# A change to a kernel

A Trainium2 kernel in raw Bass. Each change is traced through the code before it is run; then its result is given, and at the end why.

## The inputs

From the reference program:

~~~python
kernel_name = 'mk_gnn_preln_d2_gnn_r8_8cc54d'
~~~

The reference program's inputs, by name, type and shape:

~~~text
x: float32 [12500, 64]
src: int32 [212500]
dst: int32 [212500]
edge_attr_64: float32 [212500, 64]
L0_gnn_W1: float32 [64, 128]
L0_gnn_b1: float32 [128]
L0_gnn_W2: float32 [128, 64]
L0_gnn_b2: float32 [64]
L0_gnn_bn_gamma: float32 [64]
L0_gnn_bn_beta: float32 [64]
L1_gnn_W1: float32 [64, 64]
L1_gnn_b1: float32 [64]
L1_gnn_W2: float32 [64, 64]
L1_gnn_b2: float32 [64]
L1_gnn_ln_w: float32 [1]
L1_gnn_ln_b: float32 [1]
~~~

## The kernel

This version passes the check below. Parts that the changes do not touch are left out, as marked.

~~~python
from contextlib import ExitStack
import concourse.bass as bass
from concourse import mybir
ALU = mybir.AluOpType
ACT = mybir.ActivationFunctionType
F32 = mybir.dt.float32
I32 = mybir.dt.int32
F16 = mybir.dt.float16
BF16 = mybir.dt.bfloat16
FP8 = mybir.dt.float8e4
X = mybir.AxisListType.X
ds = bass.ds
P = 128
F = 64
FE = F + 1
HID = 128
PN = 125
W = 96
NT = 10
SUB = 5
NSUB = PN // SUB
XC = 3 * F + 2
AP_STEP = 4
NSLOT = 4
NEDGE = 2
NS = 2
NOH = 4
NA = 4
NBANK = 3
TURN_GAP = 2.6
DENSE = (54, 69, 69)
RED = 2
MARGIN = 1024
LAG = 125
SCALE = 16.0
EPS = 1e-05
MAGIC = 12582912.0
GW = 0.8
NCH = 4
JH = 4
TG = 7
PIECE = 20
EARLY = 150
def make_plan(k, D, built, groups, with_gather, at0, J, reach):
    LEAD = NSUB + 6 if k == 0 else 2
# ... lines 46 to 51 left out
    else:
        old = [w for w in range(D) if w not in built]
        n_b = 0
        for q in range(D):
# ... lines 56 to 58 left out
            else:
                seq.append(("loaded", old.pop(0)))
        assert not old and n_b == len(built)
    b = at0["b"]
    for q, (kind, w) in enumerate(seq):
        last = None
        if kind == "built":
            for i in range(NSUB):
                if k == 0:
                    t = q * NSUB + i + 0.1
                else:
                    t = start[q] - 3 * NSUB + 2 + i * (3 * NSUB - 11) / NSUB
                pe.append((t, "bld", b))
                act.append((t + 0.2, "evict", (b, q, i)))
                dve.append((t - 3.3, "oh", b))
                b += 1
                last = t
            sp.append((last + 1.5, "keep", q))
        else:
            sp.append((start[q] - 3 * NSUB + 0.7, "fetch", q))
        for i in range(NSUB):
            pe.append((start[q] + i + 0.3, "app", (q, i)))
        end = start[q] + NSUB - 0.5
        dve.append((end + 1.5, "fold_v", q))
    use = []
    first = 9 if k == 0 else 90
    for n, g in enumerate(groups):
        t = first + n * (total - first - 3) / len(groups)
        pe.append((t, "grp", n))
        dve.append((t - 5.6, "S", n))
        if k == 0:
            sp.append((t - 12.5, "edges", n))
            dve.append((t - 5.2, "rest1", n))
            dve.append((t - 4.2, "rest2", n))
        dve.append((t + 2.4, "fold_q", n))
        use.append((t + 4.6, "grp", n))
    for q in range(D):
        use.append((start[q] + NSUB + 3.7, "win", q))
    use.sort()
    turn, added, t = {}, [], -100.0
    for u, (due, kind, v) in enumerate(use):
        t = max(due, t + TURN_GAP)
        turn[kind, v] = u
        pe.append((t, "turn", u))
        dve.append((t + 2.1, "add", u))
        added.append(t + 2.1)
    done = []
    for c in range(J // JH):
        lo, hi = c * JH * PN, (c + 1) * JH * PN
        last = 0
        for u, (due, kind, v) in enumerate(use):
            a, b = (seq[v][1] * PN, (seq[v][1] + 1) * PN) if kind == "win" else reach(groups[v])
            if a < hi and b > lo:
                last = u
# ... lines 113 to 115 left out
    if k == 0:
        for i, (u, c) in enumerate(done):
            t = max(added[u] + 0.5, t + (9 if i + 1 < len(done) else 3))
            pe.append((t, "hid", i))
            act.append((t + 2.0, "relu", i))
# ... lines 121 to 128 left out
    else:
        for i, (u, c) in enumerate(done):
            t = max(added[u] + 0.5, t + (12 if i + 1 < len(done) else 4))
            pe.append((t, "node", i))
            dve.append((t + 3.0, "conv", i))
# ... lines 134 to 145 left out
    if k == 1:
        for q in range(NCH):
            j0, j1 = q * J // NCH, (q + 1) * J // NCH
            s = max(stores[i] for i, (u, c) in enumerate(done) if c * JH < j1 and (c + 1) * JH > j0)
            sp.append((max(total, s) + 0.3 + 0.1 * q, "xload", q))
        for q in range(3):
            sp.append((start[D - 4 + q] + NSUB + 1.0, "fetch2", q))
# ... lines 153 to 167 left out
    return dict(D=D, seq=seq, built=built, groups=groups, gats=gats, gat_of={n: i for i, n in enumerate(gats)},
                use=[(kind, v) for _, kind, v in use], turn=turn, pe=pe, act=act, dve=dve, sp=sp, done=done, early=cutpos, **at0)
def kernel_body(nc, x, src, dst, edge, W01, b01, W02, b02, gamma, beta,
                          W11, b11, W12, b12, ln_w, ln_b, out):
    N = x.shape[0]
    E = src.shape[0]
    J = N // PN
    G = E // (P * NT)
    R = (E - G * P * NT) // 2
    assert N == J * PN and 1 < R <= P and E == G * P * NT + 2 * R and PN == NSUB * SUB
    NG = G + 1
    JF = J * F
    JC = J // NCH
# ... lines 181 to 183 left out
    QG = [(PN * d * (E // N) - MARGIN) // (P * NT) for d in DENSE]
    G0 = QG[0]
    KC = J * SUB
    NB0 = D0 * NSUB
    NBLD = (D0 + D1 - D0 + RED) * NSUB
    NC = (NBLD + P - 1) // P
    NROW = E // P
    NRB = (NROW + P - 1) // P
    SHIFT = RED * NSUB
# ... lines 193 to 195 left out
    with ExitStack() as ctx:
        def sb(name, shape, dt=F32):
            return ctx.enter_context(nc.sbuf_tensor(name, shape, dt))
        def sem(name):
            return ctx.enter_context(nc.semaphore(name))
        tables = [nc.dram_tensor(f"table{k}", [N, 3 * F], BF16, kind="Internal").ap() for k in range(3)]
        x1_dram = nc.dram_tensor("x1_dram", [N, F], F32, kind="Internal").ap()
        o_A = J * XC // 2
        n_A = J * P // 4
        counts = nc.dram_tensor("counts", [D1, P, n_A], I32, kind="Internal").ap()
# ... lines 206 to 212 left out
        o_hb = o_ob + NOH * n_ob
        o_g = max(o_hb + 2 * JH * PN, o_e + JF)
        o_S = o_g + NSLOT * NT * 3 * F // 2
        o_v = o_S + NS * NT * W // 2
        o_q = o_v + 2 * F
        AR = o_q + 2 * FE
# ... lines 219 to 223 left out
        C = arena[:, o_A:o_A + JF]
        H = arena[:, o_A + JF:o_A + 2 * JF]
# ... lines 226 to 239 left out
        iota1 = sb("iota1", [P, KC], F16)
        iota0 = sb("iota0", [P, P], F16)
        src_l = sb("src_l", [P, 2], I32)
        dst_l = sb("dst_l", [P, 2], I32)
# ... lines 244 to 246 left out
        base = sb("base", [1, NG], I32)
        iota = sb("iota", [P, P])
        rowid = sb("rowid", [P, 1], I32)
        rowf = sb("rowf", [P, 1])
# ... lines 251 to 263 left out
        bns = sb("bns", [F, 12])
        cst = sb("cst", [P, 2, J // JH])
        cneg = sb("cneg", [P, J // JH])
        lnwb = sb("lnwb", [P, 2])
        dis = sb("dis", [P, J])
        dis2 = sb("dis2", [P, J])
        sc = sb("sc", [P, 8])
        epst = sb("epst", [P, 1])
        mm = sb("mm", [P, 16])
        cnt = sb("cnt", [P, D1])
        run_i = sb("run_i", [P, NC], I32)
        run_f = sb("run_f", [P, 5, NC])
        first_f = sb("first_f", [P, NRB])
        run_first = sb("run_first", [P, NRB], I32)
        flag = sb("flag", [1, 2], I32)
        bad = sb("bad", [1, 2])
        g_src = sb("g_src", [P, NT], I32)
        g_dst = sb("g_dst", [P, NT], I32)
        g_cur = sb("g_cur", [P, NT])
        psum = ctx.enter_context(nc.psum_tensor("psum", [P, 8, 512], F32))
        ps_b = [psum[:, i, 0:KC] for i in range(NBANK)]
        ps_v = [psum[:, i, 0:3 * F + 1] for i in (4, 7)]
        ps_q = psum[0:W, 5, 0:3 * FE]
        ps_g = psum[:, 6, 0:P]
        ps_t = [psum[:, i, :] for i in range(2)]
        ps_l = [psum[:, i, :] for i in range(4)]
        ps_s = psum[:, 4, :]
        ps_r = psum[:, 4:8, :]
        Xs = arena[:, 0:o_A].bitcast(BF16).rearrange("p (j x) -> p j x", x=XC)
        Xp = [Xs[:, :, i * F:(i + 1) * F] for i in range(3)]
        def part(o, k, n):
            return arena[:, o + k * n:o + (k + 1) * n]
        def A(k):
            return part(o_A, k, n_A).bitcast(FP8).rearrange("p (j d) -> p j d", d=P)
        def oh(k):
            return part(o_oh, k, n_oh).bitcast(F16)
        def ob(k):
            return part(o_ob, k, n_ob).bitcast(F16)[:, 0:PN]
        def ebuf(k, i=0):
            return part(o_e + k * n_e, i, NT * FE)
        def e3(k):
            upper = part(o_e, k, n_e).bitcast(BF16)[:, 1:2 * n_e:2]
            return upper.rearrange("p (s t f) -> p t s f", s=3, t=NT)
        def gbuf(n):
            return part(o_g, n, NT * 3 * F // 2).bitcast(BF16).rearrange("p (t f) -> p t f", f=3 * F)
        def sbuf(n):
            return part(o_S, n, NT * W // 2).bitcast(BF16).rearrange("p (t w) -> p t w", w=W)
        def node_h(i):
            return part(o_e + i * n_st, 0, JH * F)
        def node_r(i):
            return part(o_e + i * n_st, 1, JH * F)
        def node_x(i):
            return arena[:, o_e + i * n_st + 2 * JH * F:o_e + (i + 1) * n_st].bitcast(BF16).rearrange(
                "p (j x) -> p j x", x=3 * F)
        def vbuf(k):
            return part(o_v, k, F)
        def qbuf(k):
            return part(o_q, k, FE)[0:W, :]
        order0 = []
        for n in range(max(G0, NG - G0)):
            order0 += [g for g in (G0 + n, n) if (g < NG if g >= G0 else n < G0) and (g != n or n < G0)]
        assert sorted(order0) == list(range(NG))
# ... lines 326 to 341 left out
        v_oh, p_bld, a_ev, p_app, v_fold = (sem(n) for n in ("v_oh", "p_bld", "a_ev", "p_app", "v_fold"))
        v_S, v_rest1, v_rest2, p_q, v_fq, p_win, v_add = (
            sem(n) for n in ("v_S", "v_rest1", "v_rest2", "p_q", "v_fq", "p_win", "v_add"))
        d_gat = [sem(f"d_gat{i}") for i in range(NSLOT)]
        d_edg = [sem(f"d_edg{i}") for i in range(NEDGE)]
# ... lines 347 to 365 left out
        def V(ins):
            tally["seq"] += 1
            ins.then_inc(v_seq, 1)
            dve.wait_ge(v_seq, tally["seq"])
        STRIDE = float(P * NT) * N / E
        def reach(g):
            return STRIDE * g - LAG, STRIDE * g + LAG + W
# ... lines 373 to 380 left out
        NB = len(blocks)
        EG = P * NT
        NE = NC * P
        o_run = 2 * NB * EG
        assert o_run + 3 * NE <= N + W and 2 * NE <= o_run
        def raw(k, b, r):
            return acc[0:r, (k * NB + b) * EG:(k * NB + b + 1) * EG]
# ... lines 388 to 401 left out
        def by_run(t):
            return t.rearrange("p (c e) -> p c e", e=P)
        def per_run(t):
            return t.rearrange("p (c a) -> p c a", a=1).broadcast_to([P, NC, P])
        N_RAW = NB * 16
        N_SMALL = 5 * 16
        N_W = 12 * 16
# ... lines 409 to 415 left out
        NTU = len(turns)
        N_TURN = 2 * NTU + 2 * len(keyrows)
        def bands():
            return (0, PN // 16 * 16), (PN // 16 * 16, PN)
        NBAND = 2
        def bc_f(t, j0, j1):
            return t[0:PN, j0:j1].rearrange("p (j a) -> p j a", a=1).broadcast_to([PN, j1 - j0, F])
        def v3(t, j0, j1):
            return t[0:PN, j0 * F:j1 * F].rearrange("p (j f) -> p j f", f=F)
        def v3p(t, p0, p1, j0, j1):
            return t[p0:p1, j0 * F:j1 * F].rearrange("p (j f) -> p j f", f=F)
        acc_j = acc[:, 0:N].rearrange("f (j p) -> f j p", p=PN)
        chunk = [(c * JC, (c + 1) * JC) for c in range(NCH)]
        def sp_load():
# ... lines 430 to 442 left out
            sp.dma_start(dst_l[0:R, :], dst_r).then_inc(l_small, 16)
            sp.dma_start(dstb_l[0:R, :], last.broadcast_to([R, 1])).then_inc(l_small, 16)
            for t, a in ((w01[:, :], W01), (w02[:, :], W02), (w11[0:F, :], W11), (w12[0:F, :], W12),
                         (w11[F:F + 1, :], b11.rearrange("(a b) -> a b", a=1)),
# ... lines 447 to 451 left out
            for i, a in enumerate((ln_w, ln_b)):
                sp.dma_start(lnwb[:, i:i + 1],
                             a.rearrange("(a b) -> a b", a=1).broadcast_to([P, 1])).then_inc(l_w, 16)
        def act_load():
            for c, (j0, j1) in enumerate(chunk):
                for p0, p1 in bands():
                    act.dma_start(v3p(X1, p0, p1, j0, j1), xv[p0:p1, j0:j1, :]).then_inc(l_x[c], 16)
            act.wait_ge(l_src, N_RAW)
            for b, (g0, r) in enumerate(blocks):
                act.copy(srcf[b], raw(1, b, r).bitcast(I32)).then_inc(a_raw, 1)
            act.wait_ge(l_dst, N_RAW)
            for b, (g0, r) in enumerate(blocks):
                act.copy(relf[b], raw(0, b, r).bitcast(I32)).then_inc(a_raw, 1)
        def act_runs():
            act.wait_ge(d_run, 2 * NC * 16)
            act.wait_ge(p_less, NRB)
            act.copy(src_r1, runs_i).then_inc(a_run, 1)
        def pool_iotas():
            pool.iota(seed_w, pattern=[[1, P]], base=0, channel_multiplier=0).then_inc(k_iota, 1)
            pool.iota(rowid[:, :], pattern=[[0, 1]], base=0, channel_multiplier=1).then_inc(k_iota, 1)
            pool.iota(seed_k, pattern=[[1, KC]], base=1, channel_multiplier=0).then_inc(k_iota, 1)
            pool.iota(run_i[:, :], pattern=[[P, NC]], base=0, channel_multiplier=1).then_inc(k_iota, 1)
            pool.iota(iota_si[:, 0:NB0], pattern=[[1, NB0]], base=0, channel_multiplier=0).then_inc(k_iota, 1)
            pool.iota(iota_si[:, NB0:NE], pattern=[[1, NE - NB0]], base=NB0 - SHIFT,
                      channel_multiplier=0).then_inc(k_iota, 1)
            pool.wait_ge(k_iota, 6)
            pool.memset(arena[PN // 32 * 32:P, o_A:o_A + NA * n_A], 0.0).then_inc(k_spare, 1)
            pool.wait_ge(k_spare, 1)
        def dve_constants():
            dve.wait_ge(k_iota, 6)
            V(dve.tensor_copy(iota1[:, :], seed_k))
            V(dve.tensor_copy(iota[:, :], seed_w))
            V(dve.tensor_copy(iota0[:, :], iota[:, :]))
            V(dve.tensor_copy(rowf[:, :], rowid[:, :]))
# ... lines 486 to 500 left out
        def dve_first_rows():
            V(dve.memset(first_f[:, :], 1e9))
            dve.wait_ge(l_first, NRB * 16)
            for b in range(NRB):
                r = min(P, NROW - b * P)
                V(dve.tensor_copy(first_f[0:r, b:b + 1], run_first[0:r, b:b + 1]))
            V(dve.tensor_scalar(first_f[:, :], first_f[:, :], 0.5, 1.0 / SUB, ALU.add, ALU.mult))
            for b in range(NRB):
                if b >= 2:
                    dve.wait_ge(p_less, b - 1)
                dve.tensor_scalar(less[b % 2], iota_s[:, :], first_f[:, b:b + 1], None, ALU.is_gt).then_inc(v_less, 1)
        def pe_first_rows():
            for b in range(NRB):
                pe.wait_ge(v_less, b + 1)
                for q in range(0, NE, 512):
                    m = min(512, NE - q)
                    last = pe.matmul(ps_r[:, q // 512, 0:m], onesb[:, :], less[b % 2][:, q:q + m],
                                     start=(b == 0), stop=(b == NRB - 1))
                last.then_inc(p_less, 1)
        def dve_rows():
            dve.wait_ge(p_less, NRB)
            got = ps_r.rearrange("p b n -> p (b n)")[:, 0:NE]
            eye = ident[:, :].rearrange("p (a e) -> p a e", a=1).broadcast_to([P, NC, P])
            own = rund_i.bitcast(F32)
            row = run_f[:, 1, :]
            V(dve.tensor_tensor(by_run(own), by_run(got), eye, ALU.mult))
            V(dve.tensor_reduce(row, by_run(own), X, ALU.add))
            V(dve.tensor_scalar(row, row, -1.0, 0.0, ALU.add, ALU.max))
            dve.tensor_copy(run_i[:, :], row).then_inc(v_row, 1)
        def pool_rows():
            pool.wait_ge(v_row, 1)
            for c in range(NC):
                pool.indirect_dma_start(
                    out=rows_i[:, c * P:(c + 1) * P], out_offset=None, in_=dst_row,
                    in_offset=bass.IndirectOffsetOnAxis(ap=run_i[:, c:c + 1], axis=0)).then_inc(d_row, 16)
        def dve_runs():
            dve.wait_ge(d_row, NC * 16)
            bound, row, limit, more = (run_f[:, i, :] for i in (0, 1, 2, 3))
            own = rund_i.bitcast(F32)
            V(dve.tensor_tensor(by_run(own), by_run(rows_i), per_run(bound), ALU.is_lt))
            V(dve.tensor_reduce(more, by_run(own), X, ALU.add))
            V(dve.scalar_tensor_tensor(out=row, in0=row, scalar=float(P), in1=more, op0=ALU.mult, op1=ALU.add))
            V(dve.tensor_scalar(row, row, float(E - P), None, ALU.min))
            V(dve.tensor_tensor(limit, limit, row, ALU.subtract))
            dve.tensor_copy(run_i[:, :], row).then_inc(v_run, 1)
        def pool_runs():
            pool.wait_ge(v_run, 1)
            for to, a in ((rund_i, dst), (runs_i, src)):
                for c in range(NC):
                    pool.indirect_dma_start(
                        out=to[:, c * P:(c + 1) * P], out_offset=None, in_=a.rearrange("(e b) -> e b", b=1),
                        in_offset=bass.IndirectOffsetOnAxis(ap=run_i[:, c:c + 1], axis=0)).then_inc(d_run, 16)
        def dve_keys():
            dve.wait_ge(d_run, 2 * NC * 16)
            dve.wait_ge(a_raw, 2 * NB)
            bound, limit = run_f[:, 0, :], run_f[:, 2, :]
            it = iota[:, :].rearrange("p (a e) -> p a e", a=1).broadcast_to([P, NC, P])
            V(dve.tensor_tensor(by_run(rel_r), by_run(rund_i), per_run(bound), ALU.subtract))
            V(dve.tensor_tensor(by_run(okay), it, per_run(limit), ALU.is_lt))
            V(dve.scalar_tensor_tensor(out=okay, in0=rel_r, scalar=0.0, in1=okay, op0=ALU.is_ge, op1=ALU.mult))
            V(dve.scalar_tensor_tensor(out=okay, in0=rel_r, scalar=SUB - 1.0, in1=okay, op0=ALU.is_le, op1=ALU.mult))
# ... lines 562 to 569 left out
        def pe_turn_src():
            pe.wait_ge(a_raw, NB)
            pe.wait_ge(v_ident, 1)
            for n, (t0, m) in enumerate(turns):
                if n >= 2:
                    pe.wait_ge(v_turn, n - 1)
                for i in range(m):
                    for b, (g0, r) in enumerate(blocks):
                        t = pe.transpose(ps_t[n % 2][:, i * G + g0:i * G + g0 + r], srcf[b][:, t0 + i:EG:NT],
                                         ident[0:r, 0:r])
                t.then_inc(p_turn, 1)
        def dve_turn_src():
            for n, (t0, m) in enumerate(turns):
                dve.wait_ge(p_turn, n + 1)
                got = ps_t[n % 2][:, 0:m * G].rearrange("p (t g) -> p t g", g=G)
                dve.tensor_copy(srcT[:, t0:t0 + m, :], got[:, :, G0:G]).then_inc(v_turn, 1)
        def dve_edge_lists():
            dve.wait_ge(a_raw, 2 * NB)
            for b, (g0, r) in enumerate(blocks):
                V(dve.tensor_copy(mm[0:r, 15:16], relf[b][:, 0:1]))
                V(dve.tensor_scalar(relf[b], relf[b], mm[0:r, 15:16], None, ALU.subtract))
                V(dve.tensor_reduce(mm[0:r, 4 * b:4 * b + 1], relf[b], X, ALU.max))
                V(dve.tensor_reduce(mm[0:r, 4 * b + 1:4 * b + 2], relf[b], X, ALU.min))
            dve.wait_ge(l_small, N_SMALL)
# ... lines 594 to 597 left out
            V(dve.tensor_copy(mm[0:R, 12:14], rel_l[0:R, 2:4]))
            V(dve.tensor_reduce(mm[:, 14:15], mm[:, 0:14], X, ALU.max))
            V(dve.tensor_reduce(mm[:, 15:16], mm[:, 0:14], X, ALU.min))
            V(dve.tensor_scalar(mm[:, 0:1], mm[:, 14:15], float(W - 1), None, ALU.is_gt))
# ... lines 602 to 604 left out
            V(dve.scalar_tensor_tensor(out=lag, in0=iota1[0:1, 0:NG], scalar=-STRIDE, in1=lag, op0=ALU.mult,
                                       op1=ALU.add))
            V(dve.tensor_reduce(mm[0:1, 0:1], lag, X, ALU.max))
            V(dve.tensor_reduce(mm[0:1, 1:2], lag, X, ALU.min))
            V(dve.tensor_scalar(mm[0:1, 0:1], mm[0:1, 0:1], float(LAG - 1) - STRIDE, None, ALU.is_gt))
# ... lines 610 to 612 left out
        def pe_turn_lists():
            pe.wait_ge(v_bad, 1)
            n = NTU
            for t0, m in turns:
                pe.wait_ge(v_turn, n - 1)
                for i in range(m):
                    for b, (g0, r) in enumerate(blocks):
                        t = pe.transpose(ps_t[n % 2][:, i * G + g0:i * G + g0 + r], relf[b][:, t0 + i:EG:NT],
                                         ident[0:r, 0:r])
                t.then_inc(p_turn, 1)
                n += 1
            pe.matmul(ps_s[0:1, 0:1], mm[:, 2:3], ones[:, 0:1], start=True, stop=True).then_inc(p_sum, 1)
        def dve_turn_lists():
            n = NTU
            for t0, m in turns:
                dve.wait_ge(p_turn, n + 1)
                dve.tensor_copy(relT[:, t0:t0 + m, :],
                                ps_t[n % 2][:, 0:m * G].rearrange("p (t g) -> p t g", g=G)).then_inc(v_turn, 1)
                n += 1
            dve.wait_ge(p_sum, 1)
            V(dve.tensor_scalar(bad[0:1, 0:1], ps_s[0:1, 0:1], 0.0, None, ALU.is_gt))
        def pe_turn_keys():
            pe.wait_ge(v_key, 1)
            n = 2 * NTU
            for mat in (rel_r, src_r1):
                for b0, m in keyrows:
                    pe.wait_ge(v_turn, n - 1)
                    for b in range(m):
                        t = pe.transpose(ps_t[n % 2][:, b * P:(b + 1) * P], mat[:, (b0 + b) * P:(b0 + b + 1) * P],
                                         ident[:, :])
                    t.then_inc(p_turn, 1)
                    n += 1
        def dve_turn_keys():
            n = 2 * NTU
            for tgt in (keyT, modT):
                for b0, m in keyrows:
                    dve.wait_ge(p_turn, n + 1)
                    dve.tensor_copy(tgt[:, b0 * P:(b0 + m) * P], ps_t[n % 2][:, 0:m * P]).then_inc(v_turn, 1)
                    n += 1
            dve.wait_ge(v_turn, N_TURN)
        def dve_norm():
# ... lines 654 to 666 left out
            for c, (j0, j1) in enumerate(chunk):
                dve.wait_ge(a_sd, c + 1)
                V(dve.reciprocal(var[0:PN, j0:j1], var[0:PN, j0:j1]))
                dve.scalar_tensor_tensor(out=v3(H, j0, j1), in0=v3(H, j0, j1), scalar=0.0, in1=bc_f(var, j0, j1),
                                         op0=ALU.max, op1=ALU.mult).then_inc(v_nrm, 1)
        def pool_norm():
            for c, (j0, j1) in enumerate(chunk):
                if c % 2 == 0:
                    pool.wait_ge(v_mean, c + 1)
                    pool.tensor_tensor(v3(H, j0, j1), v3(X1, j0, j1), bc_f(mean, j0, j1),
                                       ALU.subtract).then_inc(k_cen, 1)
        def act_norm():
            for c, (j0, j1) in enumerate(chunk):
                if c % 2:
                    act.wait_ge(v_cen, c // 2 + 1)
                else:
                    act.wait_ge(k_cen, c // 2 + 1)
                act.activation(C[0:PN, j0 * F:j1 * F], H[0:PN, j0 * F:j1 * F], ACT.Square).then_inc(a_sq, 1)
            for c, (j0, j1) in enumerate(chunk):
                act.wait_ge(v_var, c + 1)
                act.activation(var[0:PN, j0:j1], var[0:PN, j0:j1], ACT.Sqrt, bias=epst[0:PN, 0:1],
                               scale=1.0 / F).then_inc(a_sd, 1)
        def act_hi(k, c):
            j0, j1 = chunk[c]
            act.copy(Xp[0][0:PN, j0:j1, :], v3(H, j0, j1)).then_inc(a_hi, 1)
        def dve_rest(k, c):
            j0, j1 = chunk[c]
            dve.wait_ge(a_hi, k * NCH + c + 1)
            dve.tensor_tensor(v3(C, j0, j1), v3(H, j0, j1), Xp[0][0:PN, j0:j1, :], ALU.subtract).then_inc(v_rest, 1)
        def act_mid(k, c):
            j0, j1 = chunk[c]
            act.wait_ge(v_rest, k * NCH + c + 1)
            act.copy(Xp[1][0:PN, j0:j1, :], v3(C, j0, j1)).then_inc(a_mid, 1)
        def dve_lo(k, c):
            j0, j1 = chunk[c]
            dve.wait_ge(a_mid, k * NCH + c + 1)
            dve.tensor_tensor(Xp[2][0:PN, j0:j1, :], v3(C, j0, j1), Xp[1][0:PN, j0:j1, :], ALU.subtract).then_inc(
                v_lo, 1)
        def sp_table(k, quarters):
            for c in quarters:
                j0, j1 = chunk[c]
                sp.wait_ge(v_lo, k * NCH + c + 1)
                for p0, p1 in bands():
                    sp.dma_start(tables[k].rearrange("(j p) f -> p j f", p=PN)[p0:p1, j0:j1, :],
                                 Xs[p0:p1, j0:j1, 0:3 * F]).then_inc(st_tab, 16)
        def tab_done(k):
            return (k + 1) * NCH * NBAND * 16
        loops = [(c, j0, j0 + JH) for c, j0 in enumerate(range(0, J, JH))]
        NL = len(loops)
        assert JH * NL == J
        def dve_enter(k):
            if k == 0:
                for q in range(NEDGE):
                    V(dve.memset(ebuf(q).rearrange("p (t f) -> p t f", f=FE)[:, :, F:FE], 1.0))
                dve.wait_ge(k_zero, 1)
                dve.memset(Xs[0:PN, :, 3 * F:3 * F + 1], 1.0).then_inc(v_set, 1)
        def pe_enter(k):
            if k == 0:
                pe.wait_ge(v_lo, NCH)
                pe.wait_ge(v_set, 1)
        def pool_enter(k):
            if k < 2:
                pool.wait_ge(st_tab, tab_done(k))
            else:
                for i in range(2):
                    pool.wait_ge(st_node[i], stored(NL - 1, i))
        with_gather = [list(range(QG[k], NG)) for k in range(3)]
        plans, at0 = [], dict(b=0, d0=0, f0=0, u0=0, g0=0)
        for k in range(3):
            built = (range(D0), range(D0 - RED, D1), ())[k]
            groups = (order0, with_gather[1], with_gather[2])[k]
            pl = make_plan(k, DENSE[k], built, groups, with_gather[k], at0, J, reach)
            pl["s0"] = D1 % NA if k == 2 else 0
            plans.append(pl)
            at0 = dict(b=at0["b"] + len(built) * NSUB, d0=at0["d0"] + pl["D"], f0=at0["f0"] + len(groups),
                       u0=at0["u0"] + len(pl["use"]), g0=at0["g0"] + len(pl["gats"]))
        def shape(g):
            return (P, NT) if g < G else (R, 2)
        gat_sum, count = {}, [0] * NSLOT
# ... lines 746 to 757 left out
                if kind == "built":
                    n_kept[slot] += 16
                    b += NSUB
                    last_b[k, q] = b
                else:
                    n_got[slot] += 16
                    got_cnt[k, q] = n_got[slot]
            kept.append(list(n_kept))
        def ps_m(i):
            return psum[:, 3 if i + 1 < NL else 2, 0:JH * PN]
        def ps_n(i):
            return psum[:, 3 if i + 1 < NL else 2, :]
        def node_got(k, v):
            return ps_n(v)[0:PN, 0:JH * F].rearrange("p (j f) -> p j f", f=F)
        def stored(i, parity):
            return NBAND * 16 * len([m for m in range(i + 1) if m % 2 == parity])
        def hcol(c):
            return acc[0:F, c * JH * PN:(c + 1) * JH * PN]
        def half(pl, name, early):
            n = pl["early"][name]
            return pl[name] if early is None else pl[name][:n] if early else pl[name][n:]
        def dve_pass(k, early=None):
            pl = plans[k]
            fe = FE if k == 0 else F
            for kind, v in half(pl, "dve", early):
                if kind == "oh":
                    if k == 1 and v == pl["b"]:
                        dve.wait_ge(st_x1, NCH * NBAND * 16)
                    if v >= NOH:
                        dve.wait_ge(p_bld, v - NOH + 1)
                    dve.tensor_scalar(ob(v % NOH), iota0[:, 0:PN], modT[:, v:v + 1], None, ALU.is_equal)
                    dve.tensor_scalar(oh(v % NOH), iota1[:, :], keyT[:, v:v + 1], None,
                                      ALU.is_equal).then_inc(v_oh, 1)
                elif kind == "S":
                    g, n = pl["groups"][v], pl["f0"] + v
                    if n >= NS:
                        dve.wait_ge(p_q, n - NS + 1)
                    S = sbuf(n % NS)
                    if g < G:
                        rel = relT[:, :, g:g + 1].broadcast_to([P, NT, W])
                        it = iota0[:, 0:W].rearrange("p (a w) -> p a w", a=1).broadcast_to([P, NT, W])
                        dve.tensor_tensor(S, rel, it, ALU.is_equal).then_inc(v_S, 1)
                    else:
                        rel = relh_l[0:R, :].rearrange("p (t a) -> p t a", a=1).broadcast_to([R, 2, W])
                        it = iota0[0:R, 0:W].rearrange("p (a w) -> p a w", a=1).broadcast_to([R, 2, W])
                        dve.tensor_tensor(S[0:R, 0:2, :], rel, it, ALU.is_equal).then_inc(v_S, 1)
                elif kind in ("rest1", "rest2"):
                    parts, nt = shape(pl["groups"][v])
                    e, i = v % NEDGE, 0 if kind == "rest1" else 1
                    if i == 0:
                        dve.wait_ge(d_edg[e], (v // NEDGE + 1) * 16)
                    else:
                        dve.wait_ge(v_rest1, v + 1)
                    a = ebuf(e, i)[0:parts, 0:nt * FE]
                    upper = ebuf(e, i).bitcast(BF16)[0:parts, 1:2 * nt * FE:2]
                    dve.tensor_tensor(ebuf(e, i + 1)[0:parts, 0:nt * FE], a, upper,
                                      ALU.subtract).then_inc(v_rest1 if i == 0 else v_rest2, 1)
                elif kind == "fold_q":
                    n = pl["f0"] + v
                    dve.wait_ge(p_q, n + 1)
                    if v >= 2:
                        dve.wait_ge(p_win, pl["u0"] + pl["turn"]["grp", v - 2] + 1)
                    dve.tensor_reduce(qbuf(n % 2)[:, 0:fe], ps_q.rearrange("p (s f) -> p f s", s=3)[:, 0:fe, :],
                                      X, ALU.add).then_inc(v_fq, 1)
                elif kind == "fold_v":
                    n = pl["d0"] + v
                    dve.wait_ge(p_app, n + 1)
                    if v >= 2:
                        dve.wait_ge(p_win, pl["u0"] + pl["turn"]["win", v - 2] + 1)
                    got = ps_v[n % 2][0:PN, :]
                    if k < 2:
                        dve.tensor_copy(cnt[0:PN, v:v + 1], got[:, 3 * F:3 * F + 1])
                    dve.tensor_reduce(vbuf(n % 2)[0:PN, :], got[:, 0:3 * F].rearrange("p (s f) -> p f s", s=3), X,
                                      ALU.add).then_inc(v_fold, 1)
                elif kind == "add":
                    u = pl["u0"] + v
                    kind_u, n = pl["use"][v]
                    dve.wait_ge(p_win, u + 1)
                    if v > 0:
                        dve.wait_ge(v_add, u)
                    elif k == 1:
                        dve.wait_ge(a_loop, NL)
                    elif k == 2:
                        dve.wait_ge(a_scopy, NL)
                    if kind_u == "grp":
                        g = pl["groups"][n]
                        b = dve.value_load(base[0:1, g:g + 1], min_val=0, max_val=N - 1)
                        win = acc[0:fe, ds(b, W)]
                        dve.tensor_tensor(win, win, ps_g[0:fe, 0:W], ALU.add).then_inc(v_add, 1)
                    else:
                        w = pl["seq"][n][1]
                        win = acc[0:F, w * PN:(w + 1) * PN]
                        dve.scalar_tensor_tensor(out=win, in0=ps_g[0:F, 0:PN], scalar=1.0 / SCALE, in1=win,
                                                 op0=ALU.mult, op1=ALU.add).then_inc(v_add, 1)
                elif kind == "conv":
                    u, c = pl["done"][v]
                    m = (k - 1) * NL + v
                    dve.wait_ge(p_node, m + 1)
                    if v == 0 and k == 1:
                        dve.wait_ge(st_x1, NCH * NBAND * 16)
                        dve.wait_ge(k_cen, NCH // 2 + NCH - 1)
                    elif v == 0:
                        for i in range(2):
                            dve.wait_ge(st_node[i], stored(NL - 1, i))
                    elif v >= 2 and k == 1:
                        dve.wait_ge(p_self, v - 1)
                    if k == 1:
                        dve.scalar_tensor_tensor(out=v3(node_h(v % 2), 0, JH), in0=node_got(k, v), scalar=0.0,
                                                 in1=bc_f(dis2, c * JH, (c + 1) * JH), op0=ALU.max,
                                                 op1=ALU.mult).then_inc(v_conv, 1)
                    else:
                        dve.scalar_tensor_tensor(out=v3(C2, c * JH, (c + 1) * JH), in0=node_got(k, v), scalar=0.0,
                                                 in1=bc_f(dis, c * JH, (c + 1) * JH), op0=ALU.max, op1=ALU.mult,
                                                 accum_out=cst[0:PN, 0, c:c + 1]).then_inc(v_conv, 1)
                elif kind == "nrest":
# ... lines 873 to 883 left out
                elif kind == "flag":
                    i = min(k, 1)
                    dve.wait_ge(p_sum, SUM_CHECK[i])
                    got = (ps_s if k == 0 else ps_t[0])[0:1, 0:1]
                    V(dve.tensor_scalar(bad[0:1, 1:2], got, SCALE * QG[i] * EG, None, ALU.is_equal))
                    V(dve.tensor_scalar(bad[0:1, 1:2], bad[0:1, 1:2], -1.0, 1.0, ALU.mult, ALU.add))
                    V(dve.tensor_tensor(bad[0:1, 0:1], bad[0:1, 0:1], bad[0:1, 1:2], ALU.max))
                    dve.tensor_copy(flag[0:1, i:i + 1], bad[0:1, 0:1]).then_inc(v_flag, 1)
            if not early:
                dve.wait_ge(v_add, pl["u0"] + len(pl["use"]))
        def pe_nodes(to, c, wt):
            for j in range(c * JH, (c + 1) * JH):
                last = pe.matmul(to[0:PN, (j - c * JH) * F:(j - c * JH + 1) * F], acc_j[0:FE, j, :], wt[:, :],
                                 start=True, stop=True)
            return last
        def pe_pass(k, early=None):
            pl = plans[k]
            fe = FE if k == 0 else F
            xc = 3 * F + 1 if k < 2 else 3 * F
            for kind, v in half(pl, "pe", early):
# ... lines 904 to 931 left out
                elif kind == "grp":
                    g, n = pl["groups"][v], pl["f0"] + v
                    parts, nt = shape(g)
                    S = sbuf(n % NS)
                    gathered = v in pl["gat_of"]
                    pe.wait_ge(v_S, n + 1)
                    if n >= 1:
                        pe.wait_ge(v_fq, n)
                    if k == 0:
                        pe.wait_ge(v_rest2, v + 1)
                        for t in range(nt):
                            last = pe.matmul(ps_q, S[0:parts, t, :], e3(v % NEDGE)[0:parts, t, :, :],
                                             start=(t == 0), stop=(t == nt - 1 and not gathered))
                    if gathered:
                        slot = (pl["g0"] + pl["gat_of"][v]) % NSLOT
# ... lines 947 to 953 left out
                elif kind == "hid":
                    u, c = pl["done"][v]
                    pe.wait_ge(v_add, pl["u0"] + u + 1)
                    if v == 0:
                        pe.wait_ge(l_w, N_W)
# ... lines 959 to 977 left out
                elif kind == "node":
                    u, c = pl["done"][v]
                    pe.wait_ge(v_add, pl["u0"] + u + 1)
                    if v == 0:
                        pe.wait_ge(a_dsq, 1)
# ... lines 983 to 996 left out
                elif kind == "count":
# ... lines 998 to 1000 left out
                    pe.matmul((ps_s if k == 0 else ps_t[0])[0:1, 0:1], mm[0:PN, 15:16], ones[0:PN, 0:1], start=True,
                              stop=True).then_inc(p_sum, 1)
                elif kind == "turn":
                    u = pl["u0"] + v
                    kind_u, n = pl["use"][v]
                    if u >= 1:
                        pe.wait_ge(v_add, u)
                    if kind_u == "grp":
                        m = pl["f0"] + n
                        pe.wait_ge(v_fq, m + 1)
                        pe.transpose(ps_g[0:fe, 0:W], qbuf(m % 2)[:, 0:fe], ident[0:W, 0:W]).then_inc(p_win, 1)
                    else:
                        m = pl["d0"] + n
                        pe.wait_ge(v_fold, m + 1)
                        pe.transpose(ps_g[0:F, 0:PN], vbuf(m % 2)[0:PN, :], ident[0:PN, 0:PN]).then_inc(p_win, 1)
        def act_pass(k, early=None):
            pl = plans[k]
            for kind, v in half(pl, "act", early):
                if kind == "evict":
                    b, q, i = v
# ... lines 1021 to 1028 left out
                    act.activation(A(slot)[0:PN, :, i * SUB:(i + 1) * SUB],
                                   ps_b[b % NBANK][0:PN, :].rearrange("p (j r) -> p j r", r=SUB), ACT.Copy,
                                   scale=SCALE, saturate=False).then_inc(a_ev, 1)
                elif kind == "relu":
                    act.wait_ge(p_hid, v + 1)
# ... lines 1034 to 1082 left out
        def pool_gather(k, i):
            pl = plans[k]
            g = pl["groups"][pl["gats"][i]]
            parts, nt = shape(g)
            slot = (pl["g0"] + i) % NSLOT
            for t in range(nt):
                idx = srcT[:, t, g - G0:g - G0 + 1] if g < G else src_l[0:R, t:t + 1]
                pool.indirect_dma_start(
                    out=gbuf(slot)[0:parts, t, :], out_offset=None, in_=tables[k],
                    in_offset=bass.IndirectOffsetOnAxis(ap=idx, axis=0)).then_inc(d_gat[slot], 16)
        def pool_pass(k):
            pl = plans[k]
            for i in range(len(pl["gats"])):
                if i >= NSLOT:
                    pool.wait_ge(p_q, pl["f0"] + pl["gats"][i - NSLOT] + 1)
                pool_gather(k, i)
        def sp_xs(k, c, signal):
            j0, j1 = chunk[c]
            for p0, p1 in bands():
                sp.dma_start(Xs[p0:p1, j0:j1, 0:3 * F],
                             tables[k].rearrange("(j p) f -> p j f", p=PN)[p0:p1, j0:j1, :]).then_inc(signal, 16)
        def sp_fetch(k, v):
            pl = plans[k]
            slot = (pl["s0"] + v) % NA
            if kept_before[k, v]:
                sp.wait_ge(st_cnt[slot], kept_before[k, v])
            sp.dma_start(part(o_A, slot, n_A).bitcast(I32), counts[pl["seq"][v][1]]).then_inc(d_cnt[slot], 16)
# ... lines 1110 to 1159 left out
        SUM_CHECK = (2, 3)
        SUM_GN = (4, 5)
# ... lines 1162 to 1186 left out
        def slow_group(k, g, parts, nt):
# ... lines 1188 to 1230 left out
            with nc.Fori(0, (N + W - 1) // W, 1, engines=[pe.engine, dve.engine]) as w:
                cur = g_cur[0:parts, 0:nt].rearrange("p (t a) -> p t a", a=1).broadcast_to([parts, nt, W])
                it = iota[0:parts, 0:W].rearrange("p (a w) -> p a w", a=1).broadcast_to([parts, nt, W])
                dve.tensor_tensor(S[0:parts, 0:nt, :], cur, it, ALU.is_equal).then_inc(t_S, 1)
                pe.wait_ge(t_S, 1)
                pe.sem_clear(t_S)
# ... lines 1237 to 1251 left out
                win = acc[0:rows_a, ds(w * W, W)]
                dve.tensor_tensor(win, win, ps_g[0:rows_a, 0:W], ALU.add).then_inc(t_add, 1)
                dve.wait_ge(t_add, 1)
                dve.sem_clear(t_add)
# ... lines 1256 to 1343 left out
        def load_flag(i):
            for eng in engines:
                eng.wait_ge(v_flag, i + 1)
            return nc.values_load(flag[0:1, i:i + 1], engines=[e.engine for e in engines], min_val=0, max_val=1)
        tgrp = [(c, j, min(j1, j + TG)) for c, (j0, j1) in enumerate(chunk) for j in range(j0, j1, TG)]
        NTG = len(tgrp)
        TPC = NTG // NCH
# ... lines 1351 to 1366 left out
        def act_bn_root():
            act.wait_ge(v_bvar, 1)
            act.activation(bns[:, 4:5], bns[:, 4:5], ACT.Sqrt, bias=epst[0:F, 0:1], scale=1.0 / N).then_inc(a_bsd, 1)
            act.wait_ge(v_bn, 1)
        def act_affine(c):
            act.activation(hcol(c), hcol(c), ACT.Identity, bias=bns[:, 6:7], scale=bns[:, 5:6]).then_inc(a_aff, 1)
        def x1_got(g):
            c, j0, j1 = tgrp[g]
            return ps_t[g % 2][0:PN, 0:(j1 - j0) * FE].rearrange("p (j f) -> p j f", f=FE)
        def pe_x1():
            for g, (c, j0, j1) in enumerate(tgrp):
                pe.wait_ge(a_aff, (j1 - 1) // JH + 1)
                if g >= 2:
                    pe.wait_ge(v_x1, g - 1)
                    pe.wait_ge(a_sdeg, g - 1)
                for j in range(j0, j1):
                    o = (j - j0) * FE
                    t = pe.transpose(ps_t[g % 2][0:PN, o:o + FE], acc_j[0:FE, j, :], ident[0:FE, 0:FE])
                t.then_inc(p_x1, 1)
        def act_root_degrees(g):
            c, j0, j1 = tgrp[g]
            act.wait_ge(p_x1, g + 1)
            act.wait_ge(v_x1, g + 1)
            act.activation(dis[0:PN, j0:j1].rearrange("p (j a) -> p j a", a=1), x1_got(g)[:, :, F:FE], ACT.Sqrt,
                           bias=ones[0:PN, 0:1]).then_inc(a_sdeg, 1)
        def dve_x1(c):
            j0, j1 = chunk[c]
            if c == 0:
                dve.wait_ge(l_xr, NBAND * 16)
            for g in range(c * TPC, (c + 1) * TPC):
                _, a0, a1 = tgrp[g]
                dve.wait_ge(p_x1, g + 1)
                dve.tensor_tensor(v3(X1g, a0, a1), x1_got(g)[:, :, 0:F], v3(H, a0, a1), ALU.add).then_inc(v_x1, 1)
            dve.wait_ge(v_x1, (c + 1) * TPC)
            V(dve.tensor_reduce(mean[0:PN, j0:j1], v3(X1g, j0, j1), X, ALU.add))
            dve.tensor_scalar(mean[0:PN, j0:j1], mean[0:PN, j0:j1], 1.0 / F, None, ALU.mult).then_inc(v_mean, 1)
        def dve_center(c):
            j0, j1 = chunk[c]
            dve.wait_ge(v_mean, NCH + c + 1)
            dve.tensor_tensor(v3(H, j0, j1), v3(X1g, j0, j1), bc_f(mean, j0, j1), ALU.subtract).then_inc(v_cen, 1)
        def pool_center(c):
            j0, j1 = chunk[c]
            pool.wait_ge(v_mean, NCH + c + 1)
            pool.tensor_tensor(v3(H, j0, j1), v3(X1g, j0, j1), bc_f(mean, j0, j1), ALU.subtract).then_inc(k_cen, 1)
        def act_square(c):
            j0, j1 = chunk[c]
            if c == 0:
                act.wait_ge(v_cen, NCH // 2 + 1)
            else:
                act.wait_ge(k_cen, NCH // 2 + c)
            act.activation(C[0:PN, j0 * F:j1 * F], H[0:PN, j0 * F:j1 * F], ACT.Square).then_inc(a_sq, 1)
        def dve_var(c):
            j0, j1 = chunk[c]
            dve.wait_ge(a_sq, NCH + c + 1)
            dve.tensor_reduce(var[0:PN, j0:j1], v3(C, j0, j1), X, ALU.add).then_inc(v_var, 1)
        def act_deviation(c):
            j0, j1 = chunk[c]
            act.wait_ge(v_var, NCH + c + 1)
            act.activation(var[0:PN, j0:j1], var[0:PN, j0:j1], ACT.Sqrt, bias=epst[0:PN, 0:1],
                           scale=1.0 / F).then_inc(a_sd, 1)
        def dve_scale(c):
            j0, j1 = chunk[c]
            dve.wait_ge(a_sd, NCH + c + 1)
            dve.wait_ge(a_sdeg, (c + 1) * TPC)
            V(dve.tensor_tensor(var[0:PN, j0:j1], var[0:PN, j0:j1], dis[0:PN, j0:j1], ALU.mult))
            V(dve.reciprocal(var[0:PN, j0:j1], var[0:PN, j0:j1]))
            dve.scalar_tensor_tensor(out=v3(H, j0, j1), in0=v3(H, j0, j1), scalar=0.0, in1=bc_f(var, j0, j1),
                                     op0=ALU.max, op1=ALU.mult).then_inc(v_nrm, 1)
        def dve_degrees():
            V(dve.reciprocal(dis[0:PN, :], dis[0:PN, :]))
            V(dve.tensor_tensor(dis2[0:PN, :], dis[0:PN, :], dis[0:PN, :], ALU.mult))
            V(dve.tensor_scalar(w12a[:, :], w12[0:F, :], GW, None, ALU.mult))
            dve.scalar_tensor_tensor(out=w12b[0:F, :], in0=w12[0:F, :], scalar=1.0 - GW, in1=w12a[:, :],
                                     op0=ALU.mult, op1=ALU.add).then_inc(v_w12, 1)
        def sp_x1():
            for c, (j0, j1) in enumerate(chunk):
                sp.wait_ge(v_x1, (c + 1) * TPC)
                for p0, p1 in bands():
                    sp.dma_start(x1v[p0:p1, j0 * F:j1 * F], X1g[p0:p1, j0 * F:j1 * F]).then_inc(st_x1, 16)
        pieces = [(j, j + PIECE) for j in range(0, J, PIECE)]
        assert J % PIECE == 0
        def pe_node_sum(n, t):
            pe.matmul(ps_s[0:PN, 0:n], ones[0:PN, 0:PN], t, start=True, stop=True).then_inc(p_sum, 1)
# ... lines 1450 to 1473 left out
        def pe_graph_norm():
            pe.wait_ge(v_part, 1)
            pe.wait_ge(v_fold, plans[2]["d0"] + D1)
            pe_node_sum(2, sc[0:PN, 0:2])
            pe.wait_ge(v_part, 2)
            pe_node_sum(1, sc[0:PN, 5:6])
        def act_graph_norm():
            act.wait_ge(v_fv, 1)
            act.activation(sc[0:PN, 3:4], sc[0:PN, 3:4], ACT.Sqrt, bias=epst[0:PN, 0:1],
                           scale=1.0 / (N * F)).then_inc(a_fsd, 1)
            act.wait_ge(v_fb, 1)
            for c, (j0, j1) in enumerate(pieces):
                act.activation(C2[0:PN, j0 * F:j1 * F], C2[0:PN, j0 * F:j1 * F], ACT.Identity, bias=sc[0:PN, 4:5],
                               scale=sc[0:PN, 3:4]).then_inc(a_fin, 1)
        def sp_store():
            for c, (j0, j1) in enumerate(pieces):
                sp.wait_ge(v_out, c + 1)
                for p0, p1 in bands():
                    sp.dma_start(outv[p0:p1, j0:j1, :], v3p(X1f, p0, p1, j0, j1)).then_inc(st_out, 16)
            sp.wait_ge(st_out, len(pieces) * NBAND * 16)
            sp.wait_ge(st_tab, tab_done(1))
            sp.wait_ge(st_x1, NCH * NBAND * 16)
            for i in range(2):
                sp.wait_ge(st_node[i], stored(NL - 1, i))
            for i in range(NA):
                sp.wait_ge(st_cnt[i], kept[2][i])
        def pe_first():
            pe_first_rows()
            pe_turn_src()
            pe_turn_lists()
            pe_turn_keys()
            pe_enter(0)
        def act_first():
            act_load()
            act_norm()
            for c in range(NCH):
                act.wait_ge(v_nrm, c + 1)
                act_hi(0, c)
            for c in range(NCH):
                act_mid(0, c)
            act_runs()
# ... lines 1515 to 1530 left out
        def pool_first():
            pool_iotas()
            pool_norm()
            pool_rows()
            pool_runs()
            pool.wait_ge(v_key, 1)
            pool.memset(acc[:, :], 0.0).then_inc(k_zero, 1)
            pool.wait_ge(v_turn, N_TURN)
            pool.wait_ge(l_small, N_SMALL)
            pool_enter(0)
        def sp_first():
            sp_load()
            sp_table(0, range(NCH))
            sp.wait_ge(v_turn, N_TURN)
            sp.wait_ge(v_set, 1)
        def pe_second():
            pe_x1()
# ... lines 1548 to 1609 left out
        def pool_second():
            for c in range(1, NCH):
                pool_center(c)
            pool_enter(1)
        def sp_second():
            sp_x1()
            sp_table(1, (0, 1))
            sp_fetch(1, 0)
            sp_table(1, (2, 3))
            sp_fetch(1, 1)
        def passes(k, early=None):
            dve_pass(k, early)
            pe_pass(k, early)
            act_pass(k, early)
# ... lines 1624 to 1657 left out
_INS = ['x', 'src', 'dst', 'edge_attr_64', 'L0_gnn_W1', 'L0_gnn_b1', 'L0_gnn_W2', 'L0_gnn_b2',
        'L0_gnn_bn_gamma', 'L0_gnn_bn_beta', 'L1_gnn_W1', 'L1_gnn_b1', 'L1_gnn_W2', 'L1_gnn_b2',
        'L1_gnn_ln_w', 'L1_gnn_ln_b']
def kernel(**inputs):
# ... lines 1662 to 1667 left out
    for name in _INS:
        a = _np.ascontiguousarray(inputs[name])
        arrays[f"in_{name}_dram"] = a
        args.append(nc.dram_tensor(f"in_{name}_dram", a.shape, _mybir.dt.from_np(a.dtype), kind="ExternalInput").ap())
    out = nc.dram_tensor("out_0_dram", inputs['x'].shape, _mybir.dt.float32, kind="ExternalOutput").ap()
# ... lines 1673 to 1676 left out
~~~

## The check

Each version is built for the chip and then run in the instruction-level simulator with its race detector on. The run must end, and the outputs must be finite and agree with the reference within bounds. A version can fail by a data race, a semaphore race, a deadlock, NaN or inf, wrong values, a read of memory that it has not written, or a refusal by the build. The simulator fills memory that was never written with NaN and refuses most reads of bytes that still belong to an earlier tile.

## Change 1, to the kernel above

~~~diff
--- before.py
+++ after.py
@@ -285,6 +285,7 @@
         ps_v = [psum[:, i, 0:3 * F + 1] for i in (4, 7)]
         ps_q = psum[0:W, 5, 0:3 * FE]
         ps_g = psum[:, 6, 0:P]
+        ps_i = psum[:, 6, 2 * P:2 * P + W]
         ps_t = [psum[:, i, :] for i in range(2)]
         ps_l = [psum[:, i, :] for i in range(4)]
         ps_s = psum[:, 4, :]
@@ -718,6 +719,7 @@
             if k == 0:
                 for q in range(NEDGE):
                     V(dve.memset(ebuf(q).rearrange("p (t f) -> p t f", f=FE)[:, :, F:FE], 1.0))
+                V(dve.tensor_copy(ps_i, iota[:, 0:W]))
                 dve.wait_ge(k_zero, 1)
                 dve.memset(Xs[0:PN, :, 3 * F:3 * F + 1], 1.0).then_inc(v_set, 1)
         def pe_enter(k):
@@ -795,12 +797,14 @@
                     S = sbuf(n % NS)
                     if g < G:
                         rel = relT[:, :, g:g + 1].broadcast_to([P, NT, W])
-                        it = iota0[:, 0:W].rearrange("p (a w) -> p a w", a=1).broadcast_to([P, NT, W])
-                        dve.tensor_tensor(S, rel, it, ALU.is_equal).then_inc(v_S, 1)
+                        it = ps_i.rearrange("p (a w) -> p a w", a=1).broadcast_to([P, NT, W])
+                        dve.scalar_tensor_tensor(out=S, in0=rel, scalar=0.0, in1=it, op0=ALU.add,
+                                                 op1=ALU.is_equal).then_inc(v_S, 1)
                     else:
                         rel = relh_l[0:R, :].rearrange("p (t a) -> p t a", a=1).broadcast_to([R, 2, W])
-                        it = iota0[0:R, 0:W].rearrange("p (a w) -> p a w", a=1).broadcast_to([R, 2, W])
-                        dve.tensor_tensor(S[0:R, 0:2, :], rel, it, ALU.is_equal).then_inc(v_S, 1)
+                        it = ps_i[0:R, :].rearrange("p (a w) -> p a w", a=1).broadcast_to([R, 2, W])
+                        dve.scalar_tensor_tensor(out=S[0:R, 0:2, :], in0=rel, scalar=0.0, in1=it, op0=ALU.add,
+                                                 op1=ALU.is_equal).then_inc(v_S, 1)
                 elif kind in ("rest1", "rest2"):
                     parts, nt = shape(pl["groups"][v])
                     e, i = v % NEDGE, 0 if kind == "rest1" else 1
@@ -843,7 +847,8 @@
                         g = pl["groups"][n]
                         b = dve.value_load(base[0:1, g:g + 1], min_val=0, max_val=N - 1)
                         win = acc[0:fe, ds(b, W)]
-                        dve.tensor_tensor(win, win, ps_g[0:fe, 0:W], ALU.add).then_inc(v_add, 1)
+                        dve.scalar_tensor_tensor(out=win, in0=ps_g[0:fe, 0:W], scalar=1.0, in1=win, op0=ALU.mult,
+                                                 op1=ALU.add).then_inc(v_add, 1)
                     else:
                         w = pl["seq"][n][1]
                         win = acc[0:F, w * PN:(w + 1) * PN]
~~~

### Trace

1. The diff in order.
   - Names: `ps_i = psum[:, 6, 2 * P:2 * P + W]`, bank 6, fp32 columns 256 to 351, all 128 partitions. `ps_g` is columns 0 to 127 of the same bank.
   - `dve_enter(0)`: one copy of `iota[:, 0:W]` into `ps_i`, through `V`.
   - "S", full group: `tensor_tensor` becomes `scalar_tensor_tensor`; in1 moves from `iota0` in SBUF to `ps_i`; `v_S` is kept.
   - "S", short group: the same on R partitions and 2 tiles.
   - "add", group: `tensor_tensor` becomes `scalar_tensor_tensor` with `ps_g` as in0, times 1.0, plus `win`; `v_add` is kept.

2. Are the operands legal? Each S has `rel` in SBUF and `ps_i` in PSUM, so a single PSUM tensor input; the add has `ps_g` in PSUM and `win` in SBUF. The Trainium skill allows at most one PSUM tensor input on the Vector engine. The write of `ps_i` is fp32, so its 4-byte write rule holds. Inputs and outputs start at partition 0. S has shape [P, 10, 96], and the broadcast of `ps_i` has step 0 over t, then step 1 over w, staying in its row. Legal.

3. Are the values the same? `rel + 0.0 == iota` equals `rel == iota0` because 0 to 95 are exact in fp16 and fp32. `ps_g * 1.0 + win` is the old sum. Values agree.

4. Is `ps_i` written before its first read? `V(dve.tensor_copy(ps_i, iota[:, 0:W]))` increments `v_seq` and waits for it. The source `iota` was filled by `V(dve.tensor_copy(iota[:, :], seed_w))`. The first S belongs to `dve_pass(0)`, on the same engine; the order of these calls is partly in left-out lines, but the existing `ebuf` preset sits in the same function with the same need. Closed as far as printed.

5. Can earlier matmuls still hold bank 6 at that copy? `ps_r` spans banks 4 to 7. NBLD = (69 + 2) * 5 = 355, NC = 3, NE = 384. The loop `range(0, NE, 512)` has the single trip q = 0, m = 384, so only bank 4 is written. Turn transposes use `ps_t`, banks 0 and 1; the sum uses bank 4. Nothing printed before pass 0 touches bank 6.

6. Does a later transpose destroy the bytes of `ps_i`? `pe.transpose(ps_g[0:fe, 0:W], ...)` writes columns 0 to 95, and the window form 0 to 124. Clearing the has_written bits leaves data alone. Columns 256 to 351 keep the iota, so in the fast path the values survive. The slow path is partly left out.

7. Is the bank itself shared safely? PE writes bank 6 at each "turn". Before the change DVE touched bank 6 only in "add", fenced by `dve.wait_ge(p_win, u + 1)` on one side and `pe.wait_ge(v_add, u)` on the other. Now every S also reads it. The Trainium skill states that a TensorE write and a VectorE read in one bank and quadrant at once collide, even at disjoint columns. The transpose output starts at partition 0 and S reads all partitions, so quadrants 0 and 1 are shared. The question is whether something orders each S against each turn.

8. Waits of S: only `dve.wait_ge(p_q, n - NS + 1)`, for group n - 2's matmuls. Waits of a group turn: `v_add >= u` and `v_fq >= m + 1`; of a window turn: `v_add >= u` and `v_fold >= m + 1`. Neither names `v_S`, and S does not wait on `p_win`. Order could come only indirectly, for example: S before the released fold or previous add on DVE; S after an add that waited for the turn; or S's `p_q` belonging to a matmul queued after the turn.

9. First trips in pass 0. n = 0 and 1 have no `p_q` wait. S of group 0 is at 9 - 5.6 = 3.4, before fold_q 0 at 11.4 on DVE, so the first turn cannot start until it is done. Early pairs are closed by queue order.

10. A middle trip in pass 1. `first = 90` and its groups start at `QG[1]`; windows are spaced by start[q], whose lines are left out, so times are relative. For window q, fold_v is placed at start[q] + 6.0, its turn is due at start[q] + 8.7 and its add at 10.8. An S placed at start[q] + 8 falls after fold_v and before the add, when the preceding add has also retired. DVE issues fold_v, increments `v_fold`, then starts S. PE sees `v_fold >= m + 1` and `v_add >= u` and starts the transpose into bank 6. S streams 960 elements from bank 6 meanwhile. The S needs group n - 2's `p_q`, and that group was placed two spacings earlier, before this turn, so it gives no edge. Nothing orders the pair.

11. The group turn: fold_q at t + 2.4, turn at t + 4.6 or later, add 2.1 after. S of a later group at t' lies between fold and add when t' - 5.6 exceeds t + 2.4 and is below t + 6.7. It is likely unprotected while group n' - 2 is placed before the turn. Interleaved window turns and `TURN_GAP` 2.6 push turns later and widen this interval. With tens of groups per pass, some S meets it unless the phases happen to miss. The exact schedule rests on left-out lines of `make_plan`.

12. Last trips. In passes 1 and 2 the final S has R partitions in the short group; it has the same waits and hence the same gap. In pass 2 there are 69 windows, each with the fold-to-add interval of step 10, so the exposure repeats.

13. Do added neighbours bring another fault? No semaphore count changes: `v_S` and `v_add` still rise once per instruction, and the copy uses the tallied `v_seq`. No wait moves, so no new cycle appears.

14. Weighing: operands, values, initialization and surviving bytes close. The unclosed place is bank 6, where S on DVE and the turn on PE have no common semaphore. Disjoint columns do not help, because collisions go by bank and quadrant. The forecast is a PSUM bank conflict reported as a data race; the remaining doubt is the hidden placement of starts.

Verdict before the run: it fails with a data race (chance of passing: 9 in 100).

### Result

The version failed with a data race.

~~~text
PsumBankConflict: PSUM bank conflict (core 0): PE WRITE(psum) and the earlier DVE READ(psum) both use PSUM bank 6, partitions 0-31, and nothing orders them: the earlier instruction is DVE instruction #176 and engine PE is only synchronized with DVE instructions through #175.
Prior Instruction I-779 : DVE TensorScalarPtr out=[dt.bfloat16@arena_set+66440:[[67916, 128], [1, 960]]] in=[dt.float16@relT_set:[[1660, 128], [166, 10], [0, 96]], 0, dt.float32@psum_set+3328:[[4096, 128], [0, 10], [1, 96]]] op0=AluOpType.add reverse0=False op1=AluOpType.is_equal reverse1=False apply_transpose=False is_tensor_scalar_addr=False is_scalar_tensor_tensor=True is_tensor_tensor_scan=False negate_second_output=False  update:S[v_S]++1
Current Instruction I-9397 :  PE Matmult wait:S[v_fq]>=1 out=[dt.float32@psum_set+3072:[[4096, 65], [1, 96]]] in=[dt.float32@ident_set:[[128, 96], [1, 96]], dt.float32@arena_set+33828:[[33958, 96], [1, 65]]] start_tensor_calc=True stop_tensor_calc=True is_transpose=True tile_size=(128, 128) tile_position=(0, 0)  update:S[p_win]++1
~~~

## Trying a fix

Step 8 found this fault. The earlier access is DVE #176, an S reading `ps_i`; PE's I-9397, a group turn with `v_fq` >= 1, is ordered only through #175. A repair needs one planned order: turns wait for earlier S on `v_S`, S for earlier turns on `p_win`.

~~~diff
--- before.py
+++ after.py
@@ -103,4 +103,8 @@
         dve.append((t + 2.1, "add", u))
         added.append(t + 2.1)
+    S_at = [x[0] for x in dve if x[1] == "S"]
+    turn_at = [x[0] for x in pe if x[1] == "turn"]
+    S_before = [sum(s < w for s in S_at) for w in turn_at]
+    turns_before = [sum(w <= s for w in turn_at) for s in S_at]
     done = []
     for c in range(J // JH):
@@ -167,5 +171,6 @@
     gats = [n for n, g in enumerate(groups) if g in with_gather]
     return dict(D=D, seq=seq, built=built, groups=groups, gats=gats, gat_of={n: i for i, n in enumerate(gats)},
-                use=[(kind, v) for _, kind, v in use], turn=turn, pe=pe, act=act, dve=dve, sp=sp, done=done, early=cutpos, **at0)
+                use=[(kind, v) for _, kind, v in use], turn=turn, pe=pe, act=act, dve=dve, sp=sp, done=done, early=cutpos,
+                S_before=S_before, turns_before=turns_before, **at0)
 def kernel_body(nc, x, src, dst, edge, W01, b01, W02, b02, gamma, beta,
                           W11, b11, W12, b12, ln_w, ln_b, out):
@@ -795,4 +800,6 @@
                     if n >= NS:
                         dve.wait_ge(p_q, n - NS + 1)
+                    if pl["turns_before"][v]:
+                        dve.wait_ge(p_win, pl["u0"] + pl["turns_before"][v])
                     S = sbuf(n % NS)
                     if g < G:
@@ -1009,4 +1016,5 @@
                     u = pl["u0"] + v
                     kind_u, n = pl["use"][v]
+                    pe.wait_ge(v_S, pl["f0"] + pl["S_before"][v])
                     if u >= 1:
                         pe.wait_ge(v_add, u)
~~~

Each S and turn of a pass is now ordered one way by its planned time, and the last `add` of a pass orders the next pass. The printed waits, such as `oh` on `p_bld` 0.7 later, also run forward in time, so no cycle should arise. The risk is a left-out line that shifts times, splits the halves unevenly or uses bank 6. A pass is likely. Chance of passing: 82 in 100.

The patched version passed the check.

The pass confirms the cause: with the two waits, `p_win` before each S that has earlier turns and `v_S` before each turn, the conflict is gone. They cure it, since every S and turn of a pass now has a real order. Given up is any overlap of an S with a turn. The run tested both waits together, so neither is proven alone, and the patched version was not run on a chip. That the left-out lines of `make_plan` keep the planned times in step with the order of issue, and that no left-out line that ran uses bank 6 in another way, rests on the run and not on printed code.

## Why change 1 failed

The rule that decides it is on the Trainium skill's PSUM page: two engines in one bank and quadrant collide even at disjoint columns, and colliding reads mostly return wrong data. Before the change S read `iota0` in SBUF, and in the printed lines of the passes DVE met PE in bank 6 only in "add", fenced by `p_win` and `v_add`. A chip would be harmed whenever the two overlap (not run).

The trace in hindsight. Steps 7, 8 and 11 decided it.

Step 5, "NBLD = (69 + 2) * 5 = 355" and "only bank 4 is written", is false. `NSUB = PN // SUB` is 25, so NBLD is 1775, NC 14, NE 1792, and four trips write banks 4 to 7; `dve.wait_ge(p_less, NRB)` in `dve_rows` waits for those matmuls. Its "Nothing printed before pass 0 touches bank 6" is therefore false too, and so is the claim in step 7 that before the change DVE touched bank 6 only in "add": `dve_rows` reads `ps_r`, bank 6 included, behind `p_less`.

Step 9, "Early pairs are closed by queue order", is false: the first turn is the failing one.

Step 10, "fold_v is placed at start[q] + 6.0", is false: it is +26.0, turn due +28.7, add +30.8. An S at start[q] + 8 would therefore precede that fold.

The result settles step 14's doubt about placement. Step 4 rested on left-out call order.

To carry over. When an operand moves into a PSUM bank and quadrant that another engine reads or writes, even in disjoint columns, check that every new access is ordered, directly or through other waits, against each of that engine's accesses there, starting with the first one after the producer that releases it.
